# A change to a kernel

A Trainium2 kernel in Tile. Each change is traced through the code before it is run; then its result is given, and at the end why.

## The inputs

From the reference program:

~~~python
kernel_name = 'mk_flamingo_gated_d4_seqx_r4_e4d695'
~~~

The reference program's inputs, by name, type and shape:

~~~text
x: float32 [2, 1024, 256]
ctx_1024: float32 [2, 77, 256]
mask_1x1xSxS2_bk1: bool [1, 1, 1024, 77]
mask_SxS2_ik0: int32 [1024, 77]
g_xattn: float32 [4]
g_ffn: float32 [4]
L0_xattn_Wq: float32 [256, 256]
L0_xattn_bq: float32 [256]
L0_xattn_Wk: float32 [256, 256]
L0_xattn_bk: float32 [256]
L0_xattn_Wv: float32 [256, 256]
L0_xattn_bv: float32 [256]
L0_xattn_Wo: float32 [256, 256]
L0_xattn_bo: float32 [256]
L0_ffn_gate_w: float32 [8, 256]
L0_ffn_gate_b: float32 [8]
L0_ffn_w1: float32 [8, 256, 1024]
L0_ffn_b1: float32 [8, 1024]
L0_ffn_w3: float32 [8, 256, 1024]
L0_ffn_b3: float32 [8, 1024]
L0_ffn_w2: float32 [8, 512, 256]
L0_ffn_b2: float32 [8, 256]
L0_ffn_sw1: float32 [256, 1024]
L0_ffn_sb1: float32 [1024]
L0_ffn_sw3: float32 [256, 1024]
L0_ffn_sb3: float32 [1024]
L0_ffn_sw2: float32 [512, 256]
L0_ffn_sb2: float32 [256]
L1_xattn_Wq: float32 [256, 256]
L1_xattn_bq: float32 [256]
L1_xattn_Wk: float32 [256, 256]
L1_xattn_bk: float32 [256]
L1_xattn_Wv: float32 [256, 256]
L1_xattn_bv: float32 [256]
L1_ffn_Wg: float32 [256, 16]
L1_ffn_w1: float32 [16, 256, 1024]
L1_ffn_w2: float32 [16, 1024, 256]
L2_xattn_Wq: float32 [256, 256]
L2_xattn_bq: float32 [256]
L2_xattn_Wk: float32 [256, 256]
L2_xattn_bk: float32 [256]
L2_xattn_Wv: float32 [256, 256]
L2_xattn_bv: float32 [256]
L2_xattn_Wo: float32 [256, 256]
L2_xattn_bo: float32 [256]
L2_ffn_w1: float32 [1024, 256]
L2_ffn_b1: float32 [1024]
L2_ffn_w2: float32 [256, 1024]
L2_ffn_b2: float32 [256]
L3_xattn_Wq: float32 [256, 256]
L3_xattn_bq: float32 [256]
L3_xattn_Wk: float32 [256, 256]
L3_xattn_bk: float32 [256]
L3_xattn_Wv: float32 [256, 256]
L3_xattn_bv: float32 [256]
L3_xattn_Wo: float32 [256, 256]
L3_xattn_bo: float32 [256]
L3_ffn_gate_w: float32 [256, 8]
L3_ffn_gate_bias: float32 [8]
L3_ffn_w_gate: float32 [8, 256, 128]
L3_ffn_w_up: float32 [8, 256, 128]
L3_ffn_w_down: float32 [8, 128, 256]
L3_ffn_sw_gate: float32 [256, 256]
L3_ffn_sw_up: float32 [256, 256]
L3_ffn_sw_down: float32 [256, 256]
~~~

## The kernel

This version passes the check below. Parts that the changes do not touch are left out, as marked.

~~~python
from contextlib import ExitStack
import concourse.bass as bass
import concourse.tile as tile
from concourse import bass_isa, mybir
from concourse._compat import with_exitstack
from concourse.masks import make_identity
F32 = mybir.dt.float32
BF16 = mybir.dt.bfloat16
I32 = mybir.dt.int32
U8 = mybir.dt.uint8
AF = mybir.ActivationFunctionType
ALU = mybir.AluOpType
AX = mybir.AxisListType
PSUM = bass.MemoryType.PSUM
DRAM = bass.MemoryType.DRAM
P = 128
D = 256
NT = 2048
NTI = 16
NB = 4
TB = 512
NK = 77
NK1 = NK + 1
NH = 16
DH = 16
NST = 8
NEG = -3.0e38
MAGIC = 12582912.0
LN_EPS = 1e-5
Q_EPS = 1e-8
WBIG = 4096
# ... lines 32 to 37 stand in the diff
MATS = (("q", "k", "v", "o"), ("q", "k", "v"), ("q", "qs", "k", "ks", "v", "o"), ("q", "k", "v", "o"))
@with_exitstack
def flamingo_kernel(
    ctx, tc, x, ctxt, mask2, mask3, aw0, aw1, aw2, aw3, bcol, brow, rope, gatew, bcast,
    wbig0, b13, b2all, wbig1, wbig2, b1q, wbig3, out,
):
    nc = tc.nc
    V, S, G, T = nc.vector, nc.scalar, nc.gpsimd, nc.tensor
    const = ctx.enter_context(tc.tile_pool(name="const", bufs=1))
    xpool = ctx.enter_context(tc.tile_pool(name="xres", bufs=1))
    hpool = ctx.enter_context(tc.tile_pool(name="hT", bufs=1))
    wpool = ctx.enter_context(tc.tile_pool(name="wbig", bufs=3))
    apool = ctx.enter_context(tc.tile_pool(name="aw", bufs=1))
    lnp = ctx.enter_context(tc.tile_pool(name="ln", bufs=3))
    gp = ctx.enter_context(tc.tile_pool(name="gate", bufs=2))
    gs1 = ctx.enter_context(tc.tile_pool(name="gatestate", bufs=1))
    dram = ctx.enter_context(tc.tile_pool(name="dram", bufs=1, space=DRAM))
    psA = ctx.enter_context(tc.tile_pool(name="psA", bufs=4, space=PSUM))
    psB = ctx.enter_context(tc.tile_pool(name="psB", bufs=2, space=PSUM))
    def mm(name, dt=F32, cols=512):
        return psA.tile([P, cols], dt, tag="mm", name=name)
    def mm2(name):
        return psB.tile([P, 2, 512], F32, tag="mm2", name=name)
    xs = []
    def load_x(j):
        xb = xpool.tile([P, 4, D], F32, tag=f"x{j}", name=f"x{j}")
        nc.sync.dma_start(out=xb, in_=x[j * TB : (j + 1) * TB, :].rearrange("(k p) d -> p k d", p=P))
        xs.extend(xb[:, k, :] for k in range(4))
    load_x(0)
    ctx_sb = []
    for b in range(2):
        ct = const.tile([NK, D], F32, tag=f"ctx{b}", name=f"ctx{b}")
        nc.scalar.dma_start(out=ct, in_=ctxt[b * NK : (b + 1) * NK, :])
        ctx_sb.append(ct)
    aw_dram = (aw0, aw1, aw2, aw3)
    def load_attn(l):
        n = len(MATS[l])
        w = apool.tile([P, 6, 2, D], F32, tag="aw", name=f"aw{l}")
        nc.sync.dma_start(
            out=w[:, 0:n].rearrange("p n c e -> p (n c e)"), in_=aw_dram[l]
        )
        views = {m: w[:, k] for k, m in enumerate(MATS[l])}
        r = apool.tile([P, 2, D], F32, tag="arow", name=f"arow{l}")
        for k, m in enumerate("vo"):
            if f"{m}{l}" in ROW:
                at = ROW[f"{m}{l}"]
                nc.scalar.dma_start(
                    out=r[:, k], in_=brow.rearrange("o n -> (o n)")[at * D : (at + 1) * D].partition_broadcast(P)
# ... lines 86 to 94 left out
            w = wpool.tile([P, WBIG], F32, tag="wbig", name=f"wbig_{n}")
# ... lines 96 to 112 left out
    G.memset(ones, 1.0)
    nhalf = const.tile([P, NB], F32, tag="nhalf", name="nhalf")
    G.memset(nhalf, -0.5)
    headmask = const.tile([P, 8], F32, tag="headmask", name="headmask")
    G.affine_select(
# ... lines 118 to 120 left out
    G.affine_select(
# ... lines 122 to 136 left out
    G.memset(pick4[:, :, NK:NK1], 0.0)
    V.tensor_copy(pick4[:, :, 0:NK], hsel4.unsqueeze(2).to_broadcast([P, 4, NK]))
    ones2 = const.tile([NK1, 2, 2 * DH], F32, tag="ones2", name="ones2")
    G.memset(ones2, 0.0)
    last = const.tile([NK1, 1], F32, tag="last", name="last")
    G.memset(last, 1.0)
    G.affine_select(
        out=last, in_=last, compare_op=ALU.not_equal, fill=1e-30, base=-NK, pattern=[[0, 1]], channel_multiplier=1,
    )
    for i in range(2):
        V.tensor_copy(ones2[:, i, i * DH : (i + 1) * DH], last.to_broadcast([NK1, DH]))
# ... lines 148 to 156 left out
    def tables():
        nonlocal gw, b13_sb, b2_sb, b1q_sb, ones16, earlier, earlier16, pick, iota_c, tokid, tile128, rev
        nonlocal iota_p, iota_r, iota_t0, place3, within, iota_2p, tile256
# ... lines 160 to 169 left out
        G.memset(ones16, 1.0)
        earlier = const.tile([P, P], F32, tag="earlier", name="earlier")
        G.affine_select(
# ... lines 173 to 179 left out
        G.memset(pick[:, :, NK:NK1], 0.0)
        V.tensor_tensor(
            pick[:, :, 0:NK], hsel.unsqueeze(2).to_broadcast([P, NH, NK]),
            ident[:, 0:NK].unsqueeze(1).to_broadcast([P, NH, NK]), ALU.add,
        )
        def iota_f(name, shape, pattern, base, mult):
            ii = scratch.tile(shape, I32, tag=name + "_i", name=name + "_i")
            G.iota(ii, pattern=pattern, base=base, channel_multiplier=mult)
# ... lines 188 to 192 left out
        tile128 = iota_f("tile128", [P, NTI], [[P, NTI]], 0, 0)
        rev = iota_f("rev", [P, 16], [[-1, 16]], 16, 0)
        iota_p = iota_f("iota_p", [P, 1], [[0, 1]], 0, 1)
# ... lines 196 to 202 left out
        iota_t0 = pairs_of("iota_t0", NF0, NH0)
        place3 = iota_f("place3", [P, NQ0], [[P, NQ0]], 0, 1)
        within = const.tile([P, 16, NTI], F32, tag="within", name="within")
        G.memset(within, 1.0)
        G.memset(within[:, :, 0:1], 0.0)
        iota_2p = const.tile([P, 2], F32, tag="iota_2p", name="iota_2p")
        for k in range(2):
            V.tensor_scalar(iota_2p[:, k : k + 1], iota_p, 2.0, float(k), ALU.mult, ALU.add)
        tile256 = const.tile([P, NTI], F32, tag="tile256", name="tile256")
        V.tensor_scalar(tile256, tile128, 2.0, float(Y0), ALU.mult, ALU.add)
        for l, src, dt in ((2, mask2.bitcast(U8), U8), (3, mask3, I32)):
# ... lines 214 to 220 left out
            left = const.tile([P, NST], F32, tag=f"left{l}", name=f"left{l}")
            V.tensor_reduce(left, add, AX.X, ALU.min)
            V.tensor_scalar(left, left, -1.0, 1.0, ALU.mult, ALU.add)
            V.tensor_scalar(add, add, NEG, None, ALU.mult)
            mskp[l] = (add, left)
        scratch.release()
    gw = b13_sb = b2_sb = b1q_sb = ones16 = earlier = earlier16 = pick = iota_c = tokid = tile128 = rev = None
    iota_p = iota_r = iota_t0 = place3 = within = iota_2p = tile256 = None
    def layernorm(j, tagp, hT, each=None):
# ... lines 230 to 237 left out
        G.tensor_tensor(rs, ve, nhalf, ALU.pow)
        pts = [mm(f"hTp_{tagp}_{j}_{dc}") for dc in range(2)]
        for k in range(4):
# ... lines 241 to 244 left out
            if each is not None:
# ... lines 246 to 252 left out
    def bcl(ap, n):
        return ap.unsqueeze(2).to_broadcast([ap.shape[0], ap.shape[1], n])
    def bcm(ap, n):
        return ap.unsqueeze(1).to_broadcast([ap.shape[0], n, ap.shape[1]])
    def first_max(vals, n, oh, nm, pool=gp):
# ... lines 258 to 264 left out
        V.tensor_tensor(oh, s, bcl(m, n), ALU.is_equal)
    def two_max(vals, n, sel, nm, first=None, second=None, pool=gp):
        nb = vals.shape[1]
        a = pool.tile([P, nb, n], F32, tag=f"tm_a{nb}_{n}", name=f"tm_a_{nm}") if first is None else first
        first_max(vals, n, a, nm + "a", pool)
        rest = pool.tile([P, nb, n], F32, tag=f"tm_r{nb}_{n}", name=f"tm_r_{nm}")
        V.scalar_tensor_tensor(rest, a, NEG, vals, ALU.mult, ALU.add)
        oh = pool.tile([P, nb, n], F32, tag=f"tm_o{nb}_{n}", name=f"tm_o_{nm}") if second is None else second
        first_max(rest, n, oh, nm + "b", pool)
        V.tensor_tensor(sel, a, oh, ALU.add)
    def gate_logits(j, hT, off, n, nm, pl=None):
        pl = mm(f"lg_{nm}_{j}") if pl is None else pl
# ... lines 277 to 313 left out
    def heads_attention(l, ahead=None, behind=None):
        scale = 1.0 if l == 2 else 1.0 / 4.0
        with ExitStack() as st:
# ... lines 317 to 341 left out
            G.memset(kz[:, :, :, :, NK:NK1], 0.0)
# ... lines 343 to 347 left out
            for b in range(2):
# ... lines 349 to 356 left out
                G.memset(va, 0.0)
# ... lines 358 to 367 left out
            G.memset(madd, 0.0)
# ... lines 369 to 372 left out
                rp = wpool.tile([P, 2, NST * P], F32, tag="wbig", name="rope_sb")
# ... lines 374 to 378 left out
            def norm(j):
                if ahead is not None:
# ... lines 381 to 383 left out
                for k in range(4):
                    G.tensor_tensor(xs[4 * j + k], xs[4 * j + k], w["bo"], ALU.add)
# ... lines 386 to 497 left out
            def has(step, j, *rest):
                if 0 <= j < NB:
                    step(j, *rest)
# ... lines 501 to 511 left out
            for j in range(NB):
# ... lines 513 to 528 left out
                if behind is not None:
                    has(behind, j - 1)
            combine(NB - 1, 1)
            finish(NB - 1)
            if behind is not None:
                behind(NB - 1)
# ... lines 535 to 578 left out
            prs[j], dens[j] = pr, den
        def turned(j):
            pp = mm(f"pp{l}_{j}")
            for k in range(4):
                T.transpose(pp[:NK, k * P : (k + 1) * P], prs[j][:, k, :], ident)
            prs[j] = ap3.tile([NK, TB], F32, tag="pT", name=f"pT{l}_{j}", bufs=2)
            S.copy(prs[j], pp[:NK, :])
        def outputs(j):
            for k in range(4):
                i = 4 * j + k
                if k % 2 == 0:
                    po = mm(f"o{l}_{i}")
                half = po[:, (k % 2) * D : (k % 2 + 1) * D]
                T.matmul(half, lhsT=prs[j][:, k * P : (k + 1) * P], rhs=vs[j // 2], start=True, stop=True)
                V.scalar_tensor_tensor(xs[i], half, dens[j][:, k : k + 1], xs[i], ALU.mult, ALU.add)
        return norm, queries, scores, turned, outputs
    def route(nm, pool, pool2, oh, nf, nh, per, low, high):
        nti = oh[0].shape[1]
        n8i = 8 * nti
        def small(tag, shape, dt=F32):
            return pool.tile(shape, dt, tag=f"r_{tag}", name=f"r_{tag}_{nm}")
        sel = small("sel", [P, nti, 8])
        V.tensor_tensor(sel, oh[0], oh[1], ALU.add)
        sv = sel.rearrange("p i e -> p e i")
        pc = mm(f"r_cnt_{nm}")
        T.matmul(pc[:, 0:n8i], lhsT=earlier, rhs=sv, start=True, stop=True)
        pt = mm(f"r_tot_{nm}")
        T.matmul(pt[:, 0:n8i], lhsT=ones, rhs=sv, start=True, stop=True)
        tot = small("tot", [P, 8, nti])
        totf = tot.rearrange("p e i -> p (e i)")
        V.tensor_copy(totf, pt[:, 0:n8i])
        run = small("run", [P, 8, nti])
        V.tensor_tensor_scan(
            run.rearrange("p e i -> p (e i)"), within[:, 0:8].rearrange("p e i -> p (e i)"), totf, 0.0, ALU.mult, ALU.add
        )
        cmp = small("c8", [P, 8, 8])
        n8 = small("n8", [P, 8])
        both, pair, odd, uptop, uptoo = (small(t, [P, 8]) for t in ("both", "pair", "odd", "uptop", "uptoo"))
        V.tensor_tensor(cmp, bcl(run[:, :, nti - 1], 8), bcm(iota_r, 8), ALU.is_gt)
        V.tensor_reduce(both, cmp, AX.X, ALU.add)
        V.tensor_scalar(n8, run[:, :, nti - 1], float(P), None, ALU.subtract)
        V.tensor_tensor(cmp, bcl(n8, 8), bcm(iota_r, 8), ALU.is_gt)
        V.tensor_reduce(pair, cmp, AX.X, ALU.add)
        V.tensor_tensor(odd, both, pair, ALU.subtract)
        V.tensor_tensor_scan(uptop, ones[:, 0:8], pair, 0.0, ALU.mult, ALU.add)
        V.tensor_tensor_scan(uptoo, ones[:, 0:8], odd, 0.0, ALU.mult, ALU.add)
# ... lines 625 to 630 stand in the diff
        V.tensor_scalar(oddat, oddat, over, 2.0 * nf, ALU.add, ALU.add)
        V.scalar_tensor_tensor(oddat, oddat, float(P), ends, ALU.mult, ALU.subtract)
        V.tensor_tensor(diff, uptop, pair, ALU.subtract)
        V.scalar_tensor_tensor(diff, diff, 2.0 * P, oddat, ALU.mult, ALU.subtract)
        nt = nf + nh
        cx = small("cx", [P, nt, 8])
        te = small("te", [P, nt])
        V.tensor_tensor(cx, bcm(uptop, nt), bcl(iota_t0, 8), ALU.is_le)
        V.tensor_reduce(te, cx, AX.X, ALU.add)
        th, thc = small("th", [P, nh]), small("thc", [P, nh])
        V.tensor_scalar(th, iota_c[:, 0:nh], over, None, ALU.subtract)
        V.tensor_tensor(cx[:, 0:nh], bcm(uptoo, nh), bcl(th, 8), ALU.is_le)
        V.tensor_reduce(thc, cx[:, 0:nh], AX.X, ALU.add)
        V.tensor_scalar(th, te[:, nf:nt], 8.0, None, ALU.is_lt)
        V.tensor_tensor(te[:, nf:nt], te[:, nf:nt], th, ALU.mult)
        V.tensor_tensor(te[:, nf:nt], te[:, nf:nt], thc, ALU.add)
        V.tensor_scalar(te, te, 7.0, float(P), ALU.min, ALU.mult)
        wrow = small("wr", [P, nt], I32)
        V.tensor_scalar(wrow, te, iota_p, None, ALU.add)
        V.tensor_tensor(run, run, tot, ALU.subtract)
        V.tensor_tensor(run, run, pc[:, 0:n8i].rearrange("p (e i) -> p e i", i=nti), ALU.add)
        V.tensor_tensor(tot, run, bcl(ends, nti), ALU.is_lt)
        V.tensor_tensor(tot, tot, bcl(diff, nti), ALU.mult)
        V.tensor_tensor(run, run, tot, ALU.add)
        V.tensor_tensor(run, run, bcl(oddat, nti), ALU.add)
        rv = run.rearrange("p e i -> p i e")
        rowf = small("rf", [P, 2, nti])
        for k in range(2):
            V.tensor_tensor(sel, oh[k], rv, ALU.mult)
            V.tensor_reduce(rowf[:, k, :], sel, AX.X, ALU.add)
        rf = rowf.rearrange("p k i -> p (k i)")
        row = small("row", [P, 2 * nti], I32)
        V.tensor_copy(row, rf)
        nn = 2 * nti
        qq, rr = small("q", [P, nn]), small("r", [P, nn])
        V.tensor_scalar(qq, rf, 1.0 / P, 0.5 / P - 0.5, ALU.mult, ALU.add)
        V.tensor_scalar(qq, qq, MAGIC, None, ALU.add)
        V.tensor_scalar(qq, qq, MAGIC, None, ALU.subtract)
        V.scalar_tensor_tensor(rr, qq, -float(P), rf, ALU.mult, ALU.add)
        nq = 2 * nf + nh
        ps = mm(f"r_slot_{nm}")
        for n in range(0, nn, per):
            grp = slice(n, n + per)
            k, i = n // nti, n % nti
            a = pool2.tile([P, per, P], BF16, tag="r_a", name=f"r_a_{nm}_{n}")
            V.tensor_tensor(a, bcm(iota_c, per), bcl(rr[:, grp], P), ALU.is_equal)
            b = pool2.tile([P, 2, per, nq], BF16, tag="r_b", name=f"r_b_{nm}_{n}")
            V.tensor_tensor(b[:, 1], bcm(iota_c[:, 0:nq], per), bcl(qq[:, grp], nq), ALU.is_equal)
            V.tensor_scalar(b[:, 0], b[:, 1], low[:, k : k + 1], None, ALU.mult)
            V.tensor_tensor(b[:, 1], b[:, 1], bcl(high[:, i : i + per], nq), ALU.mult)
            for u in range(per):
                T.matmul(
                    ps[:, 0 : 2 * nq], lhsT=a[:, u, :], rhs=b[:, :, u, :],
                    start=(n + u == 0), stop=(n + u == nn - 1),
# ... lines 685 to 691 stand in the diff
    h1_dram = dram.tile([NT, D], F32, tag="h_dram", name="h_dram")
    eo1_dram = dram.tile([NE * C, D], F32, tag="eo_dram", name="eo_dram")
    oh1 = gs1.tile([P, NTI, NE], BF16, tag="oh1", name="oh1")
    place1 = gs1.tile([P, NTI, 2, NE], BF16, tag="place1", name="place1")
    wgt1 = gs1.tile([P, NTI], F32, tag="wgt1", name="wgt1")
    row1 = gs1.tile([P, NTI], I32, tag="row1", name="row1")
    hT1 = {}
    def gate1_norm(j):
        def keep(i, h):
            nc.sync.dma_start(out=h1_dram[i * P : (i + 1) * P, :], in_=h)
        hT1[j] = new_hT(j, "f1")
        layernorm(j, "f1", hT1[j], each=keep)
    def gate1(j):
        pl = gate_logits(j, hT1[j], 8, NE, "f1")
        lg = gp.tile([P, NB, NE], F32, tag="g1l", name=f"g1l_{j}")
        V.tensor_copy(lg, pl)
        blk = slice(4 * j, 4 * j + 4)
        first_max(lg, NE, oh1[:, blk, :], f"f1_{j}")
        V.tensor_scalar(place1[:, blk, 0, :], oh1[:, blk, :], iota_p, None, ALU.mult)
        V.tensor_tensor(place1[:, blk, 1, :], oh1[:, blk, :], bcl(tile128[:, blk], NE), ALU.mult)
        m = gp.tile([P, NB], F32, tag="g1m", name=f"g1m_{j}")
        V.tensor_reduce(m, lg, AX.X, ALU.max)
        V.tensor_tensor(lg, lg, bcl(m, NE), ALU.subtract)
        S.activation(lg, lg, AF.Exp)
        V.tensor_reduce(m, lg, AX.X, ALU.add)
        V.reciprocal(wgt1[:, blk], m)
    wsh = {}
    def shared_first(n):
        wsh[n] = wpool.tile([P, 4096], F32, tag="wbig", name=f"w0s_{n}")
        nc.sync.dma_start(
            out=wsh[n], in_=wbig0[8 * P * 4096 : 9 * P * 4096].rearrange("(r f) -> r f", f=4096)
        )
    def ffn0(st1):
        h_dram = dram.tile([NT, D], F32, tag="h0_dram", name="h0_dram")
        eo_dram = dram.tile([NQ0 * P, D], F32, tag="eo0_dram", name="eo0_dram")
        with ExitStack() as st:
            f1 = st.enter_context(tc.tile_pool(name="f0a", bufs=1))
            f2 = st.enter_context(tc.tile_pool(name="f0b", bufs=2))
            f3 = st.enter_context(tc.tile_pool(name="f0c", bufs=3))
            n13 = 9 * P * 4096
            w13rows = wbig0[0:n13].rearrange("(r f) -> r f", f=4096)
            rest0 = n13 // W2
            w2rows = wbig0.rearrange("(r f) -> r f", f=W2)
            def shared_rest(n):
                w = f3.tile([P, W2], F32, tag="w02", name=f"w02s_{n}")
                nc.scalar.dma_start(out=w, in_=w2rows[rest0 + 8 * P : rest0 + 9 * P])
                wsh[n] = wsh[n], w
            shared_rest(0)
            hTs = []
            oh = [f1.tile([P, NTI, 8], F32, tag=f"oh{k}", name=f"oh0_{k}") for k in range(2)]
# ... lines 742 to 744 left out
            for j in range(NB):
                hT = new_hT(j, "f0")
                layernorm(j, "f0", hT, each=keep)
                hTs.append(hT)
                blk = slice(4 * j, 4 * j + 4)
                lg = gate_logits(j, hT, 0, 8, "f0")
# ... lines 751 to 761 left out
                two_max(bi, 8, sel, f"f0_{j}", oh[0][:, blk, :], oh[1][:, blk, :])
# ... lines 763 to 766 left out
                for k in range(2):
                    wt = gp.tile([P, NB, 8], F32, tag="g0w", name=f"g0w_{j}_{k}")
                    V.tensor_tensor(wt, comb[:, :, 0:8], oh[k][:, blk, :], ALU.mult)
                    V.tensor_reduce(wk[:, k, blk], wt, AX.X, ALU.add)
                for k in range(4):
                    pc = mm(f"cT_{j}_{k}")
                    T.transpose(pc[:9, 0:P], comb[:, k, :], ident)
                    cT = f2.tile([9, P], F32, tag="cT", name=f"cTs_{j}_{k}")
                    S.copy(cT, pc[:9, 0:P])
                    pb = mm(f"cb_{j}_{k}")
                    T.matmul(pb[:, 0:D], lhsT=cT, rhs=b2_sb, start=True, stop=True)
                    V.tensor_tensor(xs[4 * j + k], xs[4 * j + k], pb[:, 0:D], ALU.add)
            def views(w13, w2):
                return (
                    w13.rearrange("p (c w a i) -> p c w a i", c=2, w=2, a=2),
                    w2[:, 0:1024].rearrange("p (i d) -> p i d", i=4),
                    w2[:, 1024:1040].rearrange("p (w a i) -> p w a i", w=2, a=2),
                )
            def hidden(w13, bias, rhs, n, hid, nm):
                per = TB // n
                for ic in range(4):
                    if ic % per == 0:
                        g = f2.tile([P, per, n], F32, tag="ug", name=f"ug{nm}_{ic}")
                        li = f2.tile([P, per, n], F32, tag="ul", name=f"ul{nm}_{ic}")
                    if per > 1:
                        pa = mm2(f"h{nm}_{ic}")
                        both = [pa[:, a, 0 : 2 * n].rearrange("p (w t) -> p w t", w=2) for a in range(2)]
                    else:
                        both = [mm2(f"h{nm}_{ic}_{a}") for a in range(2)]
                    for a, u in enumerate((g, li)):
                        for wi in range(2):
                            for dc in range(2):
                                T.matmul(
                                    both[a][:, wi, :], lhsT=w13[:, dc, wi, a, ic * P : (ic + 1) * P], rhs=rhs(dc),
                                    start=(dc == 0), stop=(dc == 1),
                                )
                        uu = u[:, ic % per, :]
                        S.activation(uu, both[a][:, 0, :], AF.Identity, bias=bias[:, 0, a, ic : ic + 1])
                        V.scalar_tensor_tensor(
                            uu, both[a][:, 1, :], bias[:, 1, a, ic : ic + 1], uu, ALU.add, ALU.mult
                        )
                    if ic % per == per - 1:
                        part = hid[:, ic - per + 1 : ic + 1, :]
                        V.tensor_scalar(g, g, 7.0, None, ALU.min)
                        S.activation(part, g, AF.Sigmoid, scale=1.702)
                        V.tensor_scalar(li, li, -7.0, 7.0, ALU.max, ALU.min)
                        V.tensor_tensor(g, g, part, ALU.mult)
                        V.scalar_tensor_tensor(part, li, 1.0, g, ALU.add, ALU.mult)
# ... lines 815 to 821 stand in the diff
                def fetch(out, src, at):
                    G.indirect_dma_start(
                        out=out, out_offset=None, in_=src, in_offset=bass.IndirectOffsetOnAxis(ap=at, axis=0),
                    )
                xg = []
                for s, q in enumerate(pieces(t)):
                    x1 = f3.tile([P, D], F32, tag="xg0", name=f"xg0_{t}_{s}", bufs=4)
                    fetch(x1, h_dram, slot[:, q : q + 1])
                    xg.append(x1)
                w13 = wpool.tile([P, 4096], F32, tag="wbig", name=f"w0_{t}")
                fetch(w13, w13rows, wrow[:, t : t + 1])
                w2 = f3.tile([P, W2], F32, tag="w02", name=f"w02_{t}")
                fetch(w2, w2rows, wrow2[:, t : t + 1])
                loaded[t] = views(w13, w2), xg
            def turn(t):
                xgT = f2.tile([P, 2, 2 * P], F32, tag="xgT0", name=f"xgT0s_{t}")
                n = len(pieces(t)) * P
                px = mm(f"xgT0_{t}")
                pxv = px.rearrange("p (c t) -> p c t", c=2)
                for s in range(n // P):
                    for dc in range(2):
                        T.transpose(
                            pxv[:, dc, s * P : (s + 1) * P], loaded[t][1][s][:, dc * P : (dc + 1) * P], ident
                        )
                V.tensor_copy(xgT[:, :, 0:n], pxv[:, :, 0:n])
                turned[t] = xgT
            def shared(j):
                w13, w2, bias = views(*wsh[j // 2])
                hid = f2.tile([P, 4, TB], F32, tag="hid", name=f"hid_s_{j}")
                def rest():
                    for k in range(4):
                        i = 4 * j + k
                        po = mm(f"eo_s_{i}")
                        for ic in range(4):
                            T.matmul(
                                po[:, 0:D], lhsT=hid[:, ic, k * P : (k + 1) * P], rhs=w2[:, ic, :],
                                start=(ic == 0), stop=(ic == 3),
                            )
                        V.scalar_tensor_tensor(xs[i], po[:, 0:D], tg[:, 4:5], xs[i], ALU.mult, ALU.add)
                return hidden(w13, bias, lambda dc: hTs[j][:, dc, :], TB, hid, f"s_{j}"), rest
            def routed(t):
                (w13, w2, bias), _ = loaded[t]
                n = len(pieces(t)) * P
                hid = f2.tile([P, 4, 2 * P], F32, tag="hidr", name=f"hid_r_{t}")[:, :, 0:n]
                def rest():
                    po = mm(f"eo0_{t}")
                    eo = f2.tile([P, 2, D], F32, tag="eo0", name=f"eo0s_{t}")
                    for s, q in enumerate(pieces(t)):
                        for ic in range(4):
                            T.matmul(
                                po[:, s * D : (s + 1) * D], lhsT=hid[:, ic, s * P : (s + 1) * P], rhs=w2[:, ic, :],
                                start=(ic == 0), stop=(ic == 3),
                            )
                    S.copy(eo[:, 0 : n // P].rearrange("p s d -> p (s d)"), po[:, 0 : n // P * D])
                    q = pieces(t)[0]
                    nc.sync.dma_start(
# ... lines 878 to 908 stand in the diff
                        ga = lnp.tile([P, D], F32, tag="h", name=f"ga0_{i}_{k}", bufs=4)
                        G.indirect_dma_start(
                            out=ga, out_offset=None, in_=eo_dram,
                            in_offset=bass.IndirectOffsetOnAxis(ap=row[:, k * NTI + i : k * NTI + i + 1], axis=0),
                        )
                        V.scalar_tensor_tensor(xs[i], ga, wk[:, k, i : i + 1], xs[i], ALU.mult, ALU.add)
# ... lines 915 to 920 stand in the diff
            norm, queries, scores, turned1, outputs = whole_attention(1, st1)
            next(s2)
            gathered(2)
            next(s2)
            norm(0)
            gathered(3)
            next(s2)
            queries(0)
            norm(1)
            s3, rest3 = shared(3)
            next(s3)
            rest2()
            scores(0)
            queries(1)
            next(s3)
            turned1(0)
            scores(1)
            norm(2)
            next(s3)
            outputs(0)
            queries(2)
            turned1(1)
            next(s3)
            gate1_norm(0)
            scores(2)
            outputs(1)
            rest3()
        gate1(0)
        norm(3)
        turned1(2)
        gate1_norm(1)
        queries(3)
        outputs(2)
        gate1(1)
        scores(3)
        gate1_norm(2)
        turned1(3)
        gate1(2)
        outputs(3)
        gate1_norm(3)
        gate1(3)
    def combine1(j):
        for i in range(4 * j, 4 * j + 4):
            ga = lnp.tile([P, D], F32, tag="h", name=f"ga_{i}", bufs=4)
            G.indirect_dma_start(
# ... lines 966 to 969 left out
    def ffn1(meanwhile):
        with ExitStack() as st:
            f1 = st.enter_context(tc.tile_pool(name="f1a", bufs=1))
            f2 = st.enter_context(tc.tile_pool(name="f1c", bufs=2))
            f3 = st.enter_context(tc.tile_pool(name="f1b", bufs=3))
# ... lines 975 to 995 left out
            at = f1.tile([P, NTI, C], BF16, tag="atc", name="atc")
            pslot = mm("slot")
            for q in range(4):
                part = slice(4 * q, 4 * q + 4)
                V.tensor_tensor(at[:, part], bcm(iota_c, 4), bcl(loc[:, part], C), ALU.is_equal)
                for i in range(4 * q, 4 * q + 4):
                    T.matmul(
                        pslot[:, 0 : 2 * NE], lhsT=at[:, i, :], rhs=place1[:, i].rearrange("p s e -> p (s e)"),
                        start=(i == 0), stop=(i == NTI - 1),
                    )
            slotf = f1.tile([P, NE], F32, tag="slotf", name="slotf")
            V.tensor_reduce(slotf, pslot[:, 0 : 2 * NE].rearrange("p (s e) -> p e s", s=2), AX.X, ALU.add)
            slot = f1.tile([P, NE], I32, tag="slot", name="slot")
            V.tensor_copy(slot, slotf)
            xgs, xgTs, hs = {}, {}, {}
            def fetch(e):
                xgs[e] = f3.tile([P, D], F32, tag="xg", name=f"xg_{e}", bufs=4)
                G.indirect_dma_start(
# ... lines 1014 to 1016 left out
            def turn(e):
                pt = mm(f"xgT_{e}")
                for dc in range(2):
                    T.transpose(pt[:, dc * P : (dc + 1) * P], xgs[e][:, dc * P : (dc + 1) * P], ident)
                xgTs[e] = f3.tile([P, 2, C], F32, tag="xgT", name=f"xgTs_{e}")
                V.tensor_copy(xgTs[e].rearrange("p c t -> p (c t)"), pt[:, 0 : 2 * C])
            def first(e):
# ... lines 1024 to 1032 left out
                hs[e] = f2.tile([P, 2, 512], F32, tag="hh", name=f"hh_{e}")
                S.activation(hs[e][:, 0, :], ph[:, 0, :], AF.Relu)
                V.tensor_scalar(hs[e][:, 1, :], ph[:, 1, :], 0.0, None, ALU.max)
            def second(e):
# ... lines 1037 to 1043 left out
                eo = f3.tile([P, D], F32, tag="eo", name=f"eos_{e}")
# ... lines 1045 to 1057 left out
            turn(0)
            for e in range(NE):
# ... lines 1060 to 1062 left out
                if e + 1 < NE:
                    turn(e + 1)
# ... lines 1065 to 1071 left out
    def quant2():
# ... lines 1073 to 1107 left out
        q2["row"] = s2row
        q2["max"] = w2p.tile([P, NTI], F32, tag="rmax", name="rmax")
        tmp.release()
    def norm2(j):
# ... lines 1112 to 1122 left out
        G.tensor_tensor(rs, ve, nhalf, ALU.pow)
# ... lines 1124 to 1128 left out
    def ffn2(meanwhile):
        with ExitStack() as st:
            f1 = st.enter_context(tc.tile_pool(name="f2a", bufs=1))
            f2 = st.enter_context(tc.tile_pool(name="f2b", bufs=2))
            w1q, w2q = q2["w1"], q2["w2"]
            def quant_scale(mx, nm):
                al = f1.tile([P, 1], F32, tag=f"al{nm}", name=f"al{nm}")
                G.partition_all_reduce(al, mx, P, bass_isa.ReduceOp.max)
# ... lines 1137 to 1144 left out
            V.reciprocal(b2, q2["row"])
            G.tensor_tensor(b2, b2, bc[:, 24 : 24 + D], ALU.mult)
            V.tensor_scalar(q2["row"], q2["row"], tg[:, 6:7], None, ALU.mult)
            hTs = []
            for j in range(NB):
                hT = new_hT(j, "f2")
# ... lines 1151 to 1159 left out
            for p in range(2):
                xq = f1.tile([P, 2, 2, TB], BF16, tag=f"xq{p}", name=f"xq_{p}")
                for u in range(2):
                    t = f2.tile([P, 2, TB], F32, tag="t", name=f"xt_{p}_{u}")
# ... lines 1164 to 1181 left out
                            else wpool.tile([P, 4, 2 * TB], F32, tag="wbig", name=f"h2_{p}_{fc // 4}")
# ... lines 1183 to 1197 left out
            def integers(n):
                p, at = n // 4, n % 4 * 2 * P
                hq = f2.tile([P, 8, 2 * P], BF16, tag="q", name=f"hq_{n}")
                for g in range(2):
                    t = f2.tile([P, 4, 2 * P], F32, tag="t", name=f"ht_{n}_{g}")
                    V.tensor_scalar(t, hs[p, g][:, :, at : at + 2 * P], inv2, MAGIC, ALU.mult, ALU.add)
# ... lines 1204 to 1206 left out
            G.memset(less, -MAGIC)
            hqs = {0: integers(0)}
            sc2 = f1.tile([P, D], F32, tag="sc2", name="sc2")
            V.tensor_scalar(sc2, q2["row"], s_h, None, ALU.mult)
# ... lines 1211 to 1213 left out
            for i in range(NTI):
                G.tensor_tensor(xs[i], xs[i], bq2, ALU.add)
            for n in range(NTI // 2):
# ... lines 1217 to 1226 left out
                y = f2.tile([P, 2, D], F32, tag="y", name=f"y2_{n}")
# ... lines 1228 to 1235 left out
    def norm3(j):
        if not rows3:
            rows3.append(wpool.tile([P, NTI, D], F32, tag="wbig", name="h3"))
            rows3.append(wpool.tile([P, WBIG], F32, tag="wbig", name="w3sh"))
# ... lines 1240 to 1252 left out
        G.tensor_tensor(rs, ve, nhalf, ALU.pow)
# ... lines 1254 to 1260 left out
    def ffn3():
        h3, wsh = rows3
        nt = NF0 + NH0
        order = mixed(NF0, NH0)
        w3rows = wbig3[0:8].rearrange("e p f -> (e p) f")
        with ExitStack() as st:
            f1 = st.enter_context(tc.tile_pool(name="f3a", bufs=1))
            f2 = st.enter_context(tc.tile_pool(name="f3b", bufs=2))
            f3 = st.enter_context(tc.tile_pool(name="f3c", bufs=3))
            fx = st.enter_context(tc.tile_pool(name="f3d", bufs=8))
            hTs = {}
            def turned(j):
                hT = new_hT(j, "f3")
# ... lines 1274 to 1287 left out
            def gate():
                lgs = f3.tile([P, TB], F32, tag="sg", name="lgs3", bufs=4)
# ... lines 1290 to 1305 left out
                V.tensor_tensor(
                    tm.rearrange("p k (g e) -> p k g e", e=2), sf.rearrange("p k (g e) -> p k g e", e=2),
                    gsel.unsqueeze(3).to_broadcast([P, NTI, 4, 2]), ALU.mult,
                )
                sel = f1.tile([P, NTI, 8], F32, tag="g3sel", name="g3sel")
                oh = [f1.tile([P, NTI, 8], F32, tag=f"oh{k}", name=f"oh3_{k}") for k in range(2)]
                two_max(tm, 8, sel, "f3", oh[0], oh[1], pool=f1)
                return sf, sel, oh
            def weigh(sf, sel, oh):
# ... lines 1315 to 1322 left out
                for k in range(2):
                    wt = f1.tile([P, NTI, 8], F32, tag="g3w", name=f"g3w_{k}")
                    V.tensor_tensor(wt, sel, oh[k], ALU.mult)
                    V.tensor_reduce(wk[:, k], wt, AX.X, ALU.add)
                return wk
            def pieces(t):
                return range(2 * t, 2 * t + 2) if t < NF0 else range(NF0 + t, NF0 + t + 1)
# ... lines 1330 to 1333 left out
            def activated(pa, n, nm):
                sg = f3.tile([P, TB], F32, tag="sg", name=f"sg3_{nm}", bufs=4)[:, 0:n]
# ... lines 1336 to 1345 left out
            def shared(j):
                both = [views(wsh[:, u * W3 : (u + 1) * W3]) for u in range(2)]
                sgs = [hidden(w, lambda dc: hTs[j][:, dc, :], TB, f"s{j}_{u}") for u, (w, _) in enumerate(both)]
                def rest():
# ... lines 1350 to 1358 left out
                return rest
            loaded, xTs = {}, {}
            def fetch(out, src, at):
                G.indirect_dma_start(
                    out=out, out_offset=None, in_=src, in_offset=bass.IndirectOffsetOnAxis(ap=at, axis=0),
                )
            def load(t):
                xg = []
                for q in pieces(t):
                    x1 = fx.tile([P, D], F32, tag="xg", name=f"xg3_{q}", bufs=12)
                    fetch(x1, h3_dram, slot[:, q : q + 1])
                    xg.append(x1)
                w = fx.tile([P, W3], F32, tag="w3", name=f"w3_{t}")
                at = nc.sync.value_load(wrow[0:1, t : t + 1])
                nc.sync.dma_start(out=w, in_=w3rows[bass.ds(at, P), :])
                loaded[t] = views(w), xg
            def turn(t):
                n = len(pieces(t)) * P
                xT = f3.tile([P, 2, 2 * P], F32, tag="xT", name=f"xT3s_{t}")
                px = mm(f"xT3_{t}")
                pxv = px.rearrange("p (c t) -> p c t", c=2)
                for s in range(n // P):
                    for dc in range(2):
                        T.transpose(
                            pxv[:, dc, s * P : (s + 1) * P], loaded[t][1][s][:, dc * P : (dc + 1) * P], ident
                        )
                S.copy(xT[:, :, 0:n], pxv[:, :, 0:n])
                xTs[t] = xT
            def routed(t):
                (w, wd), _ = loaded[t]
                n = len(pieces(t)) * P
                sg = hidden(w, lambda dc: xTs[t][:, dc, 0:n], n, f"r{t}")
                def rest():
                    po = mm(f"eo3_{t}")
                    for s in range(n // P):
                        T.matmul(
                            po[:, s * D : (s + 1) * D], lhsT=sg[:, s * P : (s + 1) * P], rhs=wd, start=True, stop=True
                        )
                    eo = f3.tile([P, 2, D], F32, tag="eo", name=f"eo3s_{t}", bufs=4)
                    S.copy(eo[:, 0 : n // P].rearrange("p s d -> p (s d)"), po[:, 0 : n // P * D])
                    for s, q in enumerate(pieces(t)):
                        put = G.indirect_dma_start(
                            out=y3_dram, out_offset=bass.IndirectOffsetOnAxis(ap=dest[:, q : q + 1], axis=0),
                            in_=eo[:, s, :], in_offset=None,
                        )
                        tc.declare_no_dep(put.ins, group="y3", reason="rows of their own")
                        tc.add_to_no_dep_group("y3", put.ins)
                return rest
            pl = mm("lg_f3")
# ... lines 1408 to 1414 stand in the diff
            slot = f1.tile([P, NQ0], I32, tag="slot", name="slot3")
            V.tensor_scalar(tok, tok, MAGIC, None, ALU.add)
            V.tensor_scalar(slot, tok, MAGIC, None, ALU.subtract)
            free = f1.tile([P, NQ0], F32, tag="free", name="free3")
            V.tensor_scalar(free, slotf, 0.0, None, ALU.is_equal)
            V.tensor_tensor(free, free, place3, ALU.mult)
            dest = f1.tile([P, NQ0], I32, tag="dest", name="dest3")
            V.tensor_tensor(dest, slotf, free, ALU.add)
            AHEAD = 5
            late = []
            def push(rest):
                late.append(rest)
                if len(late) > 1:
                    late.pop(0)()
            for t in order[0:AHEAD]:
                load(t)
            wk = weigh(*picked)
            for j in range(3):
                push(shared(j))
            turn(order[0])
            for n, t in enumerate(order):
                push(routed(t))
                if n + 1 < nt:
                    turn(order[n + 1])
                if n + AHEAD < nt:
                    load(order[n + AHEAD])
            push(shared(3))
            late.pop(0)()
            for j in range(NB):
                y = f2.tile([P, 4, 2, D], F32, tag="y", name=f"y3_{j}")
                nc.sync.dma_start(
                    out=y.rearrange("p i k d -> p i (k d)"),
                    in_=y3_dram[Y0 + 2 * TB * j : Y0 + 2 * TB * (j + 1), :].rearrange("(i p k) d -> p i (k d)", p=P, k=2),
                )
                for k4 in range(4):
                    i = 4 * j + k4
                    for k in range(2):
                        V.scalar_tensor_tensor(xs[i], y[:, k4, k], wk[:, k, i : i + 1], xs[i], ALU.mult, ALU.add)
    def whole(steps):
        for _ in steps:
            pass
    whole(heads_attention(0, ahead=lambda j: tables() if j == 2 else shared_first(0) if j == 3 else None))
    attn_w[1] = load_attn(1)
    with ExitStack() as st1:
        ffn0(st1)
    q2["pool"] = tc.alloc_tile_pool(name="w2p", bufs=1, side="right")
# ... lines 1461 to 1467 left out
    attn3 = heads_attention(3, behind=norm3)
# ... lines 1469 to 1475 left out
def _layout(inputs):
# ... lines 1477 to 1529 left out
    rest = np.zeros((9, P, W2), w2.dtype)
    rest[:, :, 0:1024] = w2.reshape(9, 4, P, D).transpose(0, 2, 1, 3).reshape(9, P, -1)
    rest[:, :, 1024:1040] = out["b13"].reshape(P, 9, -1).transpose(1, 0, 2)
    out["wbig0"] = np.concatenate([w13.reshape(-1), rest.reshape(-1)])
# ... lines 1534 to 1549 left out
    def units(w, shared):
        u = np.concatenate([w, shared.reshape(D, 2, P).transpose(1, 0, 2)])
# ... lines 1552 to 1581 left out
~~~

## The check

Each version is built for the chip and then run in the instruction-level simulator with its race detector on. The run must end, and the outputs must be finite and agree with the reference within bounds. A version can fail by a data race, a semaphore race, a deadlock, NaN or inf, wrong values, a read of memory that it has not written, or a refusal by the build. The simulator fills memory that was never written with NaN and refuses most reads of bytes that still belong to an earlier tile. Tile gives a tile its slot at its first write; tiles of one tag take their slots in the order in which the code first writes them, while other ready work may be reordered; a deadlock over slots is found when the kernel is built.

## Change 1, to the kernel above

~~~diff
--- before.py
+++ after.py
@@ -32,6 +32,7 @@
 W3 = 768
 W2 = 1152
 NQ0, NF0, NH0 = 39, 15, 9
+NO0 = 5
 Y0 = 5120
 COL = {"q0": 0, "k0": 1, "q1": 2, "k1": 3, "q2": 4, "qs2": 5, "k2": 6, "ks2": 7, "q3": 8, "k3": 9}
 ROW = {"v0": 0, "o0": 1, "v1": 2, "v2": 3, "o2": 4, "v3": 5, "o3": 6}
@@ -625,6 +626,8 @@
         over = small("over", [P, 1])
         V.tensor_scalar(over, uptop[:, 7:8], 2.0, -2.0 * nf, ALU.mult, ALU.add)
         V.tensor_scalar(over, over, 0.0, None, ALU.max)
+        ones_used = small("used", [P, 1], I32)
+        V.tensor_tensor(ones_used, uptoo[:, 7:8], over, ALU.add)
         ends, oddat, diff = (small(t, [P, 8]) for t in ("ends", "oddat", "diff"))
         V.tensor_scalar(ends, pair, 2.0 * P, None, ALU.mult)
         V.tensor_tensor(oddat, uptoo, odd, ALU.subtract)
@@ -685,7 +688,7 @@
                 )
         slotf = small("slotf", [P, nq])
         V.tensor_reduce(slotf, ps[:, 0 : 2 * nq].rearrange("p (s q) -> p q s", s=2), AX.X, ALU.add)
-        return row, slotf, wrow
+        return row, slotf, wrow, ones_used
     def mixed(nf, nh):
         return sorted(range(nf + nh), key=lambda t: ((t + 0.5) / nf, 0) if t < nf else ((t - nf + 0.5) / nh, 1))
     NE, C, NF = 16, 128, 8
@@ -815,7 +818,7 @@
                     yield
             loaded, turned = {}, {}
             nt = NF0 + NH0
-            order = mixed(NF0, NH0)
+            order = mixed(NF0, NO0)
             def pieces(t):
                 return range(2 * t, 2 * t + 2) if t < NF0 else range(NF0 + t, NF0 + t + 1)
             def load(t):
@@ -878,31 +881,38 @@
                         out=eo_dram[q * P : q * P + n, :].rearrange("(s p) d -> p s d", p=P), in_=eo[:, 0 : n // P]
                     )
                 return hidden(w13, bias, lambda dc: turned[t][:, dc, 0:n], n, hid, f"r_{t}"), rest
-            row, slotf, wrow = route("f0", f1, f2, oh, NF0, NH0, 2, iota_p.to_broadcast([P, 2]), tile128)
+            row, slotf, wrow, used0 = route("f0", f1, f2, oh, NF0, NH0, 2, iota_p.to_broadcast([P, 2]), tile128)
             slot = f1.tile([P, NQ0], I32, tag="slot", name="slot0")
             V.tensor_copy(slot, slotf)
             wrow2 = f1.tile([P, nt], I32, tag="wrow2", name="wrow2")
             V.tensor_scalar(wrow2, wrow, rest0, None, ALU.add)
-            jobs = [(shared, 0), (shared, 1)] + [(routed, t) for t in order]
-            left = None
-            for n, (job, arg) in enumerate(jobs):
-                if n == 0:
-                    load(order[0])
-                    load(order[1])
-                steps, rest = job(arg)
-                for ic, _ in enumerate(steps):
-                    if ic == 0 and left is not None:
-                        left()
-                    if ic == 1 and n + 1 < len(jobs) and jobs[n + 1][0] is routed:
-                        turn(jobs[n + 1][1])
-                left = rest
-                if job is routed:
-                    at = order.index(arg) + 2
-                    if at < nt:
-                        load(order[at])
-                    elif at == nt:
-                        shared_first(1)
-                        shared_rest(1)
+            def chain(jobs, order, behind=None):
+                left = None
+                for n, (job, arg) in enumerate(jobs):
+                    if n == 0:
+                        load(order[0])
+                        load(order[1])
+                        if job is routed:
+                            turn(arg)
+                    steps, rest = job(arg)
+                    for ic, _ in enumerate(steps):
+                        if ic == 0 and left is not None:
+                            left()
+                        if ic == 1 and n + 1 < len(jobs) and jobs[n + 1][0] is routed:
+                            turn(jobs[n + 1][1])
+                    left = rest
+                    if job is routed:
+                        at = order.index(arg) + 2
+                        if at < len(order):
+                            load(order[at])
+                        elif at == len(order) and behind is not None:
+                            behind()
+                return left
+            def second_load():
+                shared_first(1)
+                shared_rest(1)
+            count = nc.values_load(used0[0:1, 0:1], min_val=0, max_val=NH0)
+            left = chain([(shared, 0), (shared, 1)] + [(routed, t) for t in order], order, second_load)
             def gathered(j):
                 for i in range(4 * j, 4 * j + 4):
                     for k in range(2):
@@ -915,6 +925,9 @@
             s2, rest2 = shared(2)
             next(s2)
             left()
+            rare = range(NF0 + NO0, nt)
+            with tc.If(count > NO0):
+                chain([(routed, t) for t in rare], rare)()
             prefetch(1)
             gathered(0)
             gathered(1)
@@ -1408,7 +1421,7 @@
             for j in range(NB):
                 turned(j)
             picked = gate()
-            row, slotf, wrow = route("f3", f1, f2, picked[2], NF0, NH0, 4, iota_2p, tile256)
+            row, slotf, wrow, _ = route("f3", f1, f2, picked[2], NF0, NH0, 4, iota_2p, tile256)
             tok = f1.tile([P, NQ0], F32, tag="tok", name="tok3")
             V.tensor_scalar(tok, slotf, -float(Y0), 0.0, ALU.add, ALU.max)
             V.tensor_scalar(tok, tok, 0.5, -0.25, ALU.mult, ALU.add)
~~~

### Trace

1. The hunks in order.
 a. `NO0 = 5`, a new constant.
 b. In `route`, `ones_used`, an I32 `[P, 1]` tile under new tag `r_used`, written by one VectorE add.
 c. `route` returns a fourth item.
 d. `order = mixed(NF0, NO0)`, 20 tiles in place of 24.
 e. The job loop becomes `chain(jobs, order, behind)`. A `values_load` of `used0[0:1, 0:1]` is added, and the loads of the second shared weights move into `second_load`.
 f. `with tc.If(count > NO0)` runs tiles 20 to 23, touching tags `wbig`, `w02`, `xg0`, `xgT0`, `ug`, `ul`, `hidr`, `eo0`, PSUM tags `mm` and `mm2`, and `eo_dram`.
 g. The `f3` call unpacks four items.

2. The new add: `V.tensor_tensor(ones_used, uptoo[:, 7:8], over, ALU.add)`. Both inputs are F32 `[P, 1]` in SBUF starting at partition 0, so they share a quadrant. The output is I32 in SBUF. `uptoo` is written by the last scan above it, and `over` by `V.tensor_scalar(over, over, 0.0, None, ALU.max)` just before. The Trainium skill warns that VectorE's own order does not protect a same-engine read after write; Tile generates that wait from the tracked access. The values are small integers, so the fp32 sum and the conversion are exact. The name `used` under `small` collides with no printed tag. Legal.

3. Does the number mean "half tiles used"? With `nf = 15`, `over = max(2 * pairs - 30, 0)`: each pair beyond 15 turns into two single tiles. `uptoo[:, 7]` is the total of `odd`. The line `V.tensor_scalar(oddat, oddat, over, 2.0 * nf, ...)` puts the odd tiles at block 30 + over + rank, and excess pairs fall on blocks 30 onward. So used singles fill blocks 30, 31, ... up to 30 + count − 1, without a gap. `pieces(t)` gives block 15 + t, so t = 15 is block 30 and t = 19 is block 34. With count ≤ 5 no row lies in blocks 35 to 38, which belong to t = 20 to 23. The threshold `count > 5` is the exact one.

4. Can count leave `[0, 9]`? The slot count 39 = 2·15 + 9 is the passing code's capacity. There are 4096 assignments over 8 experts, and the sum of ceil(cnt/128) is at most 32 + 7 = 39. If pairs ≥ 15, count = odd + 2·pairs − 30 ≤ 9; otherwise count = odd ≤ 8. The bound `max_val=NH0` holds, so a bound check on the loaded value would not trip.

5. Is the value the same for every engine? `tot` comes from a matmul with `ones` as lhsT, so each partition holds the totals, and `values_load` reads partition 0 of an I32 tile that is never rewritten afterwards. The kernel already uses `value_load` from an I32 tile in `ffn3`. All engines take the same branch.

6. `mixed(15, 5)` sorts `range(20)`, with keys dividing by 15 or 5. Tiles 0 to 19 each occur once. `wrow`, `wrow2` and `slot` still cover 24, 24 and 39 columns, so indices 20 to 23 and slot columns 35 to 38 are written before the branch.

7. First `chain` call. At n = 0 the job is `shared`, so there is no early `turn`. `load(order[0])` and `load(order[1])` run. Trip n = 1 (shared 1) turns `order[0]` at ic 1. Routed trip k loads `order[k + 2]`. At k = 18, `at == 20 == len(order)` calls `second_load`, as the old loop did at its second-to-last tile. At k = 19, `at` is 21 and nothing loads. `left` is the last routed tile's `rest`, called after `next(s2)`. Equivalent to the former loop with fewer trips.

8. The branch by hand. `rare` is range(20, 24), and indexing and `.index` work on a range. n = 0: load(20), load(21), turn(20), routed(20), turn(21) at ic 1, load(22). n = 1: rest20 at ic 0, turn(22), load(23). n = 2: rest21, turn(23); `at` is 4 and `behind` is None. n = 3: rest22. The trailing `()` calls rest23. The early `turn(arg)` supplies `turned[20]`, which no earlier job makes. Every `turned` and `loaded` entry precedes its read.

9. Can slots deadlock inside the branch? `wbig` has 3 slots. `w0s_1` is live until `shared(3)`; tiles 18 and 19 had their last reads before the branch. So w0_20 and w0_21 take the two others, and w0_22 waits only for the matmuls of `hidden` for tile 20, already traced.

10. `w02` is tighter: 3 slots, with w02s_1 live until rest3, then w02_20 and w02_21. The write of w02_22 comes in code before rest20, which is the last reader of w02_20. Is this a cycle? rest20 needs `hid` of tile 20, a PSUM `mm` slot, `eo0` and a sync DMA; none of these needs w02_22 or later Pool work. Other ready work may be scheduled ahead of the waiting fetch, so rest20 goes first, the slot is freed and the fetch follows. The same for 23 behind rest21. No cycle; only overlap is lost.

11. Does the half-done `shared(2)` block anything? The branch cannot be interleaved with outer work, so slots held across it matter. `next(s2)` ran ic 0 with `per = 1`: `ug`, `ul` and both `mm2` tiles were fully consumed before `yield`. `hid` stays live, but rare tiles use `hidr`. Each `mm2` tile is two banks, and a rare tile uses one in each `ic` step with `per = 4`. PSUM starts and stops are unchanged: `start=(dc == 0)`, each group finished before the next in its bank. Closed.

12. `xg0` has 4 slots and a rare tile needs one each. `eo0`, `xgT0` and `hidr` have two, each read by the tile's own turn, hidden and rest steps. `prefetch(1)` follows the branch in code; its body is partly left out, but its `wbig` request comes later in tag order. Whether an earlier prefetch holds a slot is not printed; with only one free slot, w0_21 would wait for routed(20), still without a cycle.

13. If the branch is skipped, blocks 35 to 38 of `eo_dram` stay unwritten. Are they read? `gathered` uses `in_offset=...row[...]`, and `row` holds only assigned positions, below block 35 by step 3. If it is taken, the branch writes them through `nc.sync.dma_start` before `gathered(0)` in code, and Tile tracks `eo_dram`; no no-dep declaration covers it. Neither NaN nor a race follows.

14. Condition and semaphores: `tc.If` on a loaded value is a supported Tile construct, and Tile emits the waits across it. No hand-written semaphore appears. The comparison is `>` where the documented form shows `<`; that leaves a small builder risk. Both `route` callers unpack four values.

15. Weighing: the riskiest new access is the gather from `eo_dram` with four blocks conditionally unwritten. It closes on `ones_used = uptoo[:, 7:8] + over`, which matches the gap-free placement by `oddat`. The next risk, the `w02` slots inside the branch, closes on rest20 being independent of the waiting fetch. The forecast is that the version passes, with the residue on how the builder treats the conditional.

Verdict before the run: it passes the check (chance of passing: 77 in 100).

### Result

The version deadlocked.

~~~text
DeadlockException: Deadlock detected!
Tile arow2_5439 (needed by I-5440, InstDMACopy from kernel.py::85) is waiting for a slot of tag 'arow' of pool 'aw' (bufs=1); all of that tag's slots are held by arow1_1196.
Tile aw2_5437 (needed by I-5438, InstDMACopy from kernel.py::77) is waiting for a slot of tag 'aw' of pool 'aw' (bufs=1); all of that tag's slots are held by aw1_1194.
Tile w0_20_4108 (needed by I-4103, BassTileConditionalBlock from kernel.py::929) is waiting for a slot of tag 'wbig' of pool 'wbig' (bufs=3); only 1 of that tag's slots is held (by w0s_1_3990), but this control-flow block can't start until as many are free as its body uses.
If the tiles on a line above must be live at the same time, raise bufs= for their tag or give some of them another tag.
  line 1591, in kernel: with tile.TileContext(nc) as tc:
~~~

## Trying a fix

The message says the conditional block at line 929, whose first `wbig` tile is `w0_20`, cannot start: one of three slots is held by `w0s_1`, and the two free ones are fewer than its body uses. Tiles 20 to 23 rotate through all three slots. `second_load` writes `w0s_1` before the `tc.If`, while `shared(3)`, its last reader, comes after it and takes its `mm2`, `ug` and `ul` slots behind the block's tiles of those tags, so neither can go first. The `aw2` and `arow2` lines likely follow, as attention 1 never finishes. Tag `w02` has the same conflict through `w02s_1`. The fault is the `tc.If` placed between the second shared load and its last readers. A repair must free both tags at the block's start. Moving the load behind it does so without more SBUF; `shared(2)` reads that load, so it moves too.

~~~diff
--- before.py
+++ after.py
@@ -887,5 +887,5 @@
             wrow2 = f1.tile([P, nt], I32, tag="wrow2", name="wrow2")
             V.tensor_scalar(wrow2, wrow, rest0, None, ALU.add)
-            def chain(jobs, order, behind=None):
+            def chain(jobs, order):
                 left = None
                 for n, (job, arg) in enumerate(jobs):
@@ -906,6 +906,4 @@
                         if at < len(order):
                             load(order[at])
-                        elif at == len(order) and behind is not None:
-                            behind()
                 return left
             def second_load():
@@ -913,5 +911,5 @@
                 shared_rest(1)
             count = nc.values_load(used0[0:1, 0:1], min_val=0, max_val=NH0)
-            left = chain([(shared, 0), (shared, 1)] + [(routed, t) for t in order], order, second_load)
+            left = chain([(shared, 0), (shared, 1)] + [(routed, t) for t in order], order)
             def gathered(j):
                 for i in range(4 * j, 4 * j + 4):
@@ -923,10 +921,11 @@
                         )
                         V.scalar_tensor_tensor(xs[i], ga, wk[:, k, i : i + 1], xs[i], ALU.mult, ALU.add)
-            s2, rest2 = shared(2)
-            next(s2)
             left()
             rare = range(NF0 + NO0, nt)
             with tc.If(count > NO0):
                 chain([(routed, t) for t in rare], rare)()
+            second_load()
+            s2, rest2 = shared(2)
+            next(s2)
             prefetch(1)
             gathered(0)
~~~

After `left()` all readers of the earlier `wbig` and `w02` tiles are traced, so three slots of each can fall free. Inside the block `w02_22` takes the third slot and `w02_23` follows rest20, so program order fits. The second shared weights still precede `shared(2)` and `prefetch(1)`, and no tile is added. The risks are how the builder counts slots for four tiles in three, and a later fault around the conditional or the partly written `eo_dram` that the deadlock hid. Chance of passing: 74 in 100.

The patched version passed the check.

The run confirms that all three deadlock lines are gone; it tested the moved load and the moved `shared(2)` together, and not on a chip. It does not show whether the branch was taken. The message names only `wbig` for the block; that `w02` was short as well is inferred from the same rule, and the run does not test it apart. The patch cures the fault, giving up the second shared load's place among the last routed tiles, and `next(s2)` ahead of `left()`. "A repair must free both tags" is too strong: a body loading two tiles would need only the two free slots.

## Why change 1 failed

The rule that decides the case comes from the message: a control-flow block starts only when as many slots of a tag are free as its body uses for tiles first written in it. Before the change these tiles ran in straight-line code, where each took its slot at its own first write and could wait alone for one older tile. Two free slots did not suffice for the four `wbig` tiles of the body. The patched version was built with the same four tiles and three slots, so the block asks for no more than the tag has.

On a chip. The build stops while the instructions are being ordered, so no program exists and nothing reaches a chip.

The trace in hindsight. Step 9 went wrong: "w0_20 and w0_21 take the two others, and w0_22 waits only for the matmuls of `hidden` for tile 20". It assumed that the branch can start with fewer slots free and take the rest one by one, as straight-line code does. Step 10 made the same assumption for `w02`, and step 12 went further, holding that even one free slot would leave no cycle.

Step 11 had already noted that the branch cannot be interleaved with outer work and that "slots held across it matter". It then checked `ug`, `ul`, `mm2` and `hid`, but did not subtract the second shared weights from the three `wbig` slots, although step 9 had named them as live until `shared(3)`. Step 14 put the builder risk in the comparison, where no fault was reported. Step 15 repeated the error of step 10 when it closed the slot risk inside the branch on rest20 being independent of the waiting fetch. The patched version keeps that comparison and the four blocks of `eo_dram` that only the branch writes, and it passed.

To carry over. When work is moved into a Tile `If`, count for each tag the slots its body uses for tiles first written in it against those free at the block's start, subtracting tiles that live across the block and are last read after it. Recycling inside the body does not lower that demand below the full set of slots once the body writes more tiles than the tag has.
